# A change to a kernel

A Trainium2 kernel in raw Bass. Each change is traced through the code before it is run; then its result is given, and at the end why.

## The inputs

The reference program's inputs, by name, type and shape:

~~~text
x: float32 [6250, 256]
src: int32 [100000]
dst: int32 [100000]
L0_gnn_Wl1: float32 [256, 256]
L0_gnn_Wr1: float32 [256, 256]
L0_gnn_att1: float32 [4, 64]
L0_gnn_b1: float32 [256]
L0_gnn_Wl2: float32 [256, 256]
L0_gnn_Wr2: float32 [256, 256]
L0_gnn_att2: float32 [1, 256]
L0_gnn_b2: float32 [256]
L0_ffn_gate_w: float32 [256, 8]
L0_ffn_gate_b: float32 [8]
L0_ffn_w1: float32 [8, 256, 1024]
L0_ffn_b1: float32 [8, 1024]
L0_ffn_w2: float32 [8, 1024, 256]
L0_ffn_b2: float32 [8, 256]
~~~

## The kernel

This version passes the check below. Parts that the changes do not touch are left out, as marked.

~~~python
from contextlib import ExitStack
import concourse.bass as bass
from concourse import mybir
ALU = mybir.AluOpType
ACT = mybir.ActivationFunctionType
F32 = mybir.dt.float32
I32 = mybir.dt.int32
U32 = mybir.dt.uint32
BF16 = mybir.dt.bfloat16
AX = mybir.AxisListType
P = 128
N, D, E = 6250, 256, 100000
H1 = 4
NB = -(-N // P)
LAST = N - P * (NB - 1)
NPAD = NB * P
W = D + H1
EROWS = -(-E // P) + 2
ROWS = -(-E // P)
NG = 440
assert (ROWS + NB - 1 + NB) // 2 <= NG
NS = 2 * NG
Q = 110
# ... lines 24 to 27 left out
BIG = 1.0e30
EPS = 1e-5
NX, F = 8, 1024
CAP = -(-5 * N // (4 * NX))
SLOTS = 1024
ZROW = NX * SLOTS - 1
ECH = 125
assert E % ECH == 0
AUXW = 2 * H1 + 1
AW = D + AUXW
CH = 8
# ... lines 39 to 44 stand in the diff
        self.sem, self.n = sem, 0
    def __call__(self, ins):
        ins.then_inc(self.sem, 1)
        self.n += 1
        return self.n
def bcast_mid(ap, n):
    return ap.unsqueeze(1).broadcast_to([ap.shape[0], n, ap.shape[1]])
def bcast_last(ap, n):
    return ap.unsqueeze(len(ap.shape)).broadcast_to([*ap.shape, n])
# ... lines 54 to 62 left out
    def sem(self, name):
        self.sems.append(self.nc.alloc_semaphore(f"{self.name}_{name}"))
        return self.sems[-1]
    def sb(self, name, shape, dt=F32):
        return self.stack.enter_context(self.nc.sbuf_tensor(f"{self.name}_{name}", shape, dt))
def build(nc, x, src, dst, gnn, ffn, out):
    with ExitStack() as ctx:
        def sb(name, shape, dt=F32, stack=ctx):
            return stack.enter_context(nc.sbuf_tensor(name, shape, dt))
        def dram(name, shape, dt=F32):
            return nc.dram_tensor(name, shape, dt, kind="Internal").ap()
        T = {}
# ... lines 75 to 86 left out
        T["answers"] = dram("answers", (NX * SLOTS, D))
        T["psum"] = ctx.enter_context(nc.psum_tensor("psum", [P, 8, 512], F32))
        T["x"] = sb("x_res", [P, NB, D])
        T["ident"] = sb("ident", [P, P])
# ... lines 91 to 96 stand in the diff
            T["keep_s"] = sb("keep_s", [P, NG], F32, g)
            T["is_last"] = sb("is_last", [P, NS], F32, g)
            T["cut9"] = sb("cut9", [1, NC, 2, H1, CH + 1], F32, g)
            T["src_lane"] = sb("src_lane", [P, NS], I32, g)
# ... lines 101 to 113 left out
def staged(eng, total, slots, *stages):
# ... lines 115 to 127 left out
def make_tables(nc, ph, T, x, src, dst):
    sb, sem = ph.sb, ph.sem
# ... lines 130 to 152 left out
    sel = sb("sel", [Q, 6, GQ])
# ... lines 154 to 159 stand in the diff
    tab_i = sb("tab_i", [Q, GQ], I32)
    srcT_i = sb("srcT_i", [Q, TL], I32)
    dstT_i = sb("dstT_i", [Q, TL], I32)
# ... lines 163 to 170 left out
    x_loaded = sem("x_loaded")
    rows_stored = sem("rows_stored")
    const_done = sem("const_done")
    dve_done = sem("tables_dve")
# ... lines 175 to 177 left out
    tabs_stored = sem("tabs_stored")
# ... lines 179 to 188 stand in the diff
            def after(n):
                dve.wait_ge(dve_done, n)
            def link(ins):
                after(done(ins))
# ... lines 193 to 203 left out
            for b in range(1, NB):
                dve.wait_ge(dve_done, done.n - 1)
                done(dve.tensor_scalar(junk[:, b % 2], dst_f[:], float(P * b), 0.0, ALU.is_lt, ALU.add,
                                       accum_out=below[:, b:b + 1]))
# ... lines 208 to 221 left out
            done(dve.tensor_scalar(T["last_rows"][:], last_f[:], T["part"][:], None, ALU.add))
# ... lines 223 to 240 left out
            V_ROWS[0] = done.n
# ... lines 242 to 247 stand in the diff
            link(dve.tensor_copy(dstT[:], dstT_i[:]))
            g3 = lambda t: t[:].rearrange("q (g l) -> q g l", g=GQ)
            link(dve.tensor_tensor(g3(relT), g3(dstT), bcast_last(sel[:, 0, :], 2 * P), ALU.subtract))
# ... lines 251 to 253 left out
            link(dve.scalar_tensor_tensor(dstT[:], dstT[:], 1.0, valid[:], ALU.add, ALU.mult))
# ... lines 255 to 260 stand in the diff
            done(dve.scalar_tensor_tensor(is_last[:], cut[:, 1:], -1.0, valid[:], ALU.is_lt, ALU.mult))
            for c in range(2):
# ... lines 263 to 268 stand in the diff
                done(dve.tensor_copy(T["cut9"][0:1, :, c, :, 1:],
                                     per_chunk.unsqueeze(2).broadcast_to([1, NC, H1, CH])))
            for n in range(6):
                dve.wait_ge(turned, n + 1)
# ... lines 273 to 283 left out
        def _(pool):
# ... lines 285 to 295 left out
            pool.memset(T["eps"][:], EPS).then_inc(const_done, 1)
            pool.wait_ge(dve_done, V_ROWS[0])
            pool.wait_ge(rows_stored, 64)
            for j in range(J):
                for table, to in ((T["src_rows"], srcT_i), (T["dst_rows"], dstT_i)):
                    pool.indirect_dma_start(
# ... lines 302 to 307 stand in the diff
            sp.dma_start(src_i[:], src.rearrange("(p f) -> p f", p=ECH)).then_inc(in_loaded[1], 16)
            sp.wait_ge(const_done, 10)
            sp.dma_start(T["x"][:, 0:NB - 1, :], x[0:P * (NB - 1)].rearrange("(b p) d -> p b d", p=P)
                         ).then_inc(x_loaded, 16)
            sp.dma_start(T["x"][0:LAST, NB - 1, :], x[P * (NB - 1):N]).then_inc(x_loaded, 16)
# ... lines 313 to 350 left out
        def _(pe):
            pe.wait_ge(dve_done, V_BELOW[0])
            pe.matmul(psum[:, 0, 0:NB + 1], T["ones"][0:ECH, :], below[:], start=True, stop=True
                      ).then_inc(off_counted, 1)
            for n in range(6):
                pe.wait_ge(dve_done, V_TURN[0] if n < 2 else V_TURN[1])
                what = (srcT, relT, is_last)[n // 2]
                for j in range(4):
                    jj = 4 * (n % 2) + j
                    ins = pe.transpose(psum[:, 1 + n, j * P:j * P + Q], what[:, jj * P:(jj + 1) * P],
                                       T["ident"][0:Q, 0:Q])
                ins.then_inc(turned, 1)
def heads_of(ap, heads):
    return ap.rearrange("p (h c) -> p h c", h=heads)
def at_block(t, i):
    return t[:, bass.ds(i, 1), :].rearrange("p o f -> p (o f)")
# ... lines 367 to 577 stand in the diff
                for side, m in enumerate((w_l, w_r)):
                    for a in range(2):
                        sp.dma_start(w[:, a, side, 0:D], m[a * P:(a + 1) * P, :]).then_inc(weights_in, 16)
                sp.dma_start(att_row[:], att.rearrange("h c -> (h c)").partition_broadcast(P)).then_inc(weights_in, 16)
# ... lines 582 to 605 stand in the diff
    heads = H1 if layer == 0 else 1
    S = 3
    SLOTS_G = S * CH
    LEAD = 2 * CH + 2
    HG = heads * CH
    WIDE = D + 2 * heads + 1
    XR, R, HALF = 4, 8, 4
    TURN, SMALL, SUM = 4, 5, 6
# ... lines 614 to 616 left out
    index = sb("index", [P, S, 2 * CH], I32)
    rel_row = sb("rel_row", [P, 2, HALF * GL], BF16)
    pick = sb("pick", [P, 2, HALF * GL])
    xr = sb("xr", [P, XR, W])
    relu = sb("relu", [P, 2, 2, D])
    red = sb("red", [P, 2, 2, H1])
    att_row = sb("att_row", [P, D])
    att_relu = sb("att_relu", [P, D])
# ... lines 625 to 643 left out
    landed = [sem(f"landed{k}") for k in range(2 * CH)]
# ... lines 645 to 647 left out
    stored = [sem(f"stored{k}") for k in range(R)]
    att_in, att_done, index_done, turns = sem("att_in"), sem("att_done"), sem("index_done"), sem("turns")
    picked, mixed, relu_done, red_done = sem("picked"), sem("mixed"), sem("relu_done"), sem("red_done")
# ... lines 651 to 656 left out
    shift_done, end_done, exp_done, ex_back = sem("shift_done"), sem("end_done"), sem("exp_done"), sem("ex_back")
# ... lines 658 to 662 left out
    def chunk(k, n):
        return S * n + k // CH
# ... lines 665 to 670 left out
    with nc.Block() as block:
        @block.gpsimd
        def _(pool):
            def gather(i, k, n):
                c, kc, g = chunk(k, n), k // CH, k % CH
# ... lines 676 to 688 stand in the diff
            sp.dma_start(att_row[:], weights[2].rearrange("h c -> (h c)").partition_broadcast(P)).then_inc(att_in, 16)
            sp.sem_inc(picked, 2)
            sp.sem_inc(end_done, S)
# ... lines 692 to 703 left out
            def right_rows(i, k, n):
                row = sp.value_load(T["block_row_s"][0:1, bass.ds(i, 1)], min_val=0, max_val=NPAD - P)
                sp.wait_ge(mixed, i + 1 + SLOTS_G - XR)
                sp.dma_start(xr[:, k % XR, :], T["xr"][bass.ds(row, P), :]).then_inc(xr_in[k % XR], 16)
            def store(i, k, n):
                sp.wait_ge(totalled, i + R + 1)
# ... lines 710 to 716 stand in the diff
            def indices(i, k, n):
                act.wait_ge(mixed, i + CH)
                act.sem_inc(turns, 1)
                act.copy(index[:, k // CH, :], T["src_lane"][:, bass.ds(2 * i, 2 * CH)]).then_inc(index_done, 1)
            def one_hots(i, k, n):
                for t in range(2):
                    act.activation(apart[:, k % 2, t, :], T["lane"][:, 0, :], ACT.Abs, scale=-1.0,
                                   bias=T["rel_lane"][:, bass.ds(2 * i + t, 1)]).then_inc(apart_done, 1)
# ... lines 725 to 739 left out
            def exponentials(i, k, n):
                act.wait_ge(shift_done, 2 * chunk(k, n) + 3)
                act.activation(expd[:], shifted[:], ACT.Exp).then_inc(exp_done, 1)
# ... lines 743 to 768 left out
        def _(dve):
# ... lines 770 to 822 left out
            def maxima(i, k, n):
                c, kc = chunk(k, n), k // CH
                dve.wait_ge(carry_done, c + 1)
                dve.tensor_tensor_scan(prefix[:], cut[:, kc, 0:GL], psum[0:HG, TURN, 0:GL], carry[:, 0:1],
                                       ALU.add, ALU.max).then_inc(prefix_done, 1)
                dve.wait_ge(prefix_done, c + 1)
                dve.tensor_tensor_scan(highest[:, ::-1], cut[:, kc, 1:][:, ::-1], prefix[:, ::-1], carry[:, 1:2],
                                       ALU.add, ALU.max).then_inc(highest_done, 1)
# ... lines 831 to 841 left out
            def scale(i, k, n):
# ... lines 843 to 845 left out
                if k % CH in dve_scales:
                    dve.wait_ge(aux_done, 3 * chunk(k, n) + 3)
                    both = scale_slots(k)
                    rows = both[:, :, 0:D].rearrange("p t (h c) -> p t h c", h=heads)
                    dve.tensor_tensor(rows, rows, bcast_last(both[:, :, D:D + heads], D // heads), ALU.mult
                                      ).then_inc(scaled_dve, 1)
            def add(i, k, n):
# ... lines 853 to 859 stand in the diff
                                             ALU.mult, ALU.add).then_inc(totalled, 1)
                    return
                steps = 5 * chunk(k, n)
# ... lines 863 to 877 left out
        def _(pe):
# ... lines 879 to 946 left out
def experts(nc, T, ffn, out):
    with ExitStack() as stack:
        T["give"] = stack.enter_context(nc.sbuf_tensor("give", [P, NB], I32))
        T["take"] = stack.enter_context(nc.sbuf_tensor("take", [P, NB], I32))
# ... lines 951 to 957 left out
    sb, sem = ph.sb, ph.sem
    psum = T["psum"]
    gate_w, gate_b = ffn[0:2]
    stats = sb("stats", [P, NB, 6])
    mean_var = sb("mean_var", [P, NB, 2])
    rstd = sb("rstd", [P, 2, NB])
    token = sb("token", [P, NB, W])
    h = sb("h", [P, 2, D])
    hT = sb("hT", [P, 2, 2, P])
# ... lines 967 to 977 left out
    chain, stats_done, root_done = sem("chain"), sem("stats_done"), sem("root_done")
    h_ready, h_turned, turned_sb, kept_copy = sem("h_ready"), sem("h_turned"), sem("turned_sb"), sem("kept_copy")
    gated, logit_done, diff_done, exp_done = sem("gated"), sem("logit_done"), sem("diff_done"), sem("exp_done")
# ... lines 981 to 986 left out
            def link(ins):
                dve.wait_ge(chain, done(ins))
# ... lines 989 to 1056 left out
            def turn(i, k, n):
                pe.wait_ge(turned_sb, i + 1)
                pe.wait_ge(h_ready, i + 1)
                for a in range(2):
                    ins = pe.transpose(psum[:, k, a * P:(a + 1) * P], h[:, k, a * P:(a + 1) * P], T["ident"][:])
                ins.then_inc(h_turned, 1)
# ... lines 1063 to 1103 left out
def feed_forward(nc, ph, T, ffn):
    sb, sem = ph.sb, ph.sem
    psum = T["psum"]
    _, _, w1, b1, w2, b2 = ffn
    KF = F // P
    TT = -(-CAP // P)
# ... lines 1110 to 1128 left out
    turned, turned_sb, first, mid_done, second = (
        sem("turned"), sem("turned_sb"), sem("first"), sem("mid_done"), sem("second"))
# ... lines 1131 to 1137 stand in the diff
                body(2 * n + k, k, n)
    def tile_rows(t):
        return P if t < TT - 1 else REST
    with nc.Block() as block:
        @block.sync
        def _(sp):
# ... lines 1144 to 1146 left out
            def body(e, k, n):
                sp.wait_ge(second, TT * e + TT)
                sp.wait_ge(y_done, TT * e + TT)
                sp.dma_start(tok[:, k], T["tokens"][bass.ds(e * SLOTS, SLOTS), :].rearrange("(t p) w -> p t w", p=P)
                             ).then_inc(tok_in[k], 16)
                sp.dma_start(w1_s[:, k], w1[bass.ds(e, 1)].rearrange("o (a p) f -> p (o a) f", p=P)
                             ).then_inc(w1_in[k], 16)
                sp.dma_start(w2_s[:, k], w2[bass.ds(e, 1)].rearrange("o (c p) d -> p (o c) d", p=P)
                             ).then_inc(w2_in[k], 16)
            per_expert(sp, body)
        @block.tensor
        def _(pe):
            pe.sem_inc(second, 2 * TT)
# ... lines 1160 to 1175 stand in the diff
                        m = 2 * c + half
                        pe.wait_ge(mid_done, 2 * KF * e + m + 1)
                        for a in range(2):
# ... lines 1179 to 1184 stand in the diff
                    r = tile_rows(t)
                    pe.wait_ge(y_done, TT * e + t + 2 * TT - 1)
                    for c in range(KF):
# ... lines 1188 to 1202 stand in the diff
                for c in range(KF):
                    for half, (t0, size) in enumerate(HALVES):
# ... lines 1205 to 1210 stand in the diff
                                  y[0:tile_rows(t), t % 2, :]).then_inc(y_out[t % 2], 16)
# ... lines 1212 to 1223 stand in the diff
                    r, s, tile = tile_rows(t), t % 2, TT * e + t
# ... lines 1225 to 1227 left out
                    dve.wait_ge(second, tile + 2 * TT + 1)
# ... lines 1229 to 1232 left out
                    dve.wait_ge(y_steps, 7 * tile + 2)
# ... lines 1234 to 1240 stand in the diff
                    dve.sem_inc(y_steps, 1)
                    dve.copy_predicated(yt, fin, r1).then_inc(y_done, 1)
            per_expert(dve, body)
def gather(nc, ph, T, out):
    sb, sem = ph.sb, ph.sem
    SL = 7
# ... lines 1247 to 1249 left out
    added, stored = sem("added"), sem("stored")
    with nc.Block() as block:
        @block.gpsimd
        def _(pool):
            for i in range(NB):
                if i >= SL:
                    pool.wait_ge(added, i - SL + 1)
                pool.indirect_dma_start(
                    out=got[:, i % SL, :], out_offset=None, in_=T["answers"],
                    in_offset=bass.IndirectOffsetOnAxis(ap=T["take"][:, i:i + 1], axis=0),
                    bounds_check=NX * SLOTS - 1, oob_is_err=False).then_inc(got_in[i % SL], 16)
        @block.vector
        def _(dve):
            with dve.Fori(0, NB // SL) as n:
                for k in range(SL):
                    dve.wait_ge(got_in[k], 16 * (n + 1))
                    xi = at_block(T["x"], SL * n + k)
                    dve.tensor_tensor(xi, xi, got[:, k, :], ALU.add).then_inc(added, 1)
        @block.sync
        def _(sp):
            for n in range(NB // SL):
                last = n == NB // SL - 1
                full = SL - last
                sp.wait_ge(added, SL * n + SL)
                sp.dma_start(out[P * SL * n:P * (SL * n + full)].rearrange("(b p) d -> p b d", p=P),
                             T["x"][:, SL * n:SL * n + full, :]).then_inc(stored, 16)
            sp.dma_start(out[P * (NB - 1):N], T["x"][0:LAST, NB - 1, :]).then_inc(stored, 16)
            sp.wait_ge(stored, 16 * (NB // SL + 1))
# ... lines 1278 to 1295 left out
~~~

## The check

Each version is built for the chip and then run in the instruction-level simulator with its race detector on. The run must end, and the outputs must be finite and agree with the reference within bounds. A version can fail by a data race, a semaphore race, a deadlock, NaN or inf, wrong values, a read of memory that it has not written, or a refusal by the build. The simulator fills memory that was never written with NaN and refuses most reads of bytes that still belong to an earlier tile.

## Change 1, to the kernel above

~~~diff
--- before.py
+++ after.py
@@ -39,6 +39,8 @@
 NC = NG // CH
 GL = 2 * P
 assert NC * CH == NG
+BATCH = 7
+assert NB % BATCH == 0
 NOWHERE = 1 << 20
 class Mark:
     def __init__(self, sem):
@@ -91,6 +93,8 @@
         T["ones"] = sb("ones", [P, P])
         T["lane"] = sb("lane", [P, 2, P])
         T["eps"] = sb("eps", [P, 1])
+        T["mean"] = sb("mean", [P, NB])
+        T["rstd"] = sb("rstd", [P, NB])
         with ExitStack() as g:
             T["block_row_s"] = sb("block_row_s", [1, NG], I32, g)
             T["last_rows"] = sb("last_rows", [P, NB], I32, g)
@@ -154,6 +158,9 @@
     some = sb("some", [Q, 2, GQ])
     some_row = sb("some_row", [1, 2, NG])
     last_f = sb("last_f", [P, NB])
+    stats = sb("stats", [P, NB, 6])
+    mean_var = sb("mean_var", [P, NB, 2])
+    root = sb("root", [P, NB])
     cut = sb("cut", [Q, TL + 1])
     is_last = sb("is_last", [Q, TL])
     rows_s = sb("rows_s", [Q, J], I32)
@@ -179,10 +186,10 @@
     keys_back = sem("keys_back")
     tabs_back = sem("tabs_back")
     some_stored, some_back, cuts_stored = sem("some_stored"), sem("some_back"), sem("cuts_stored")
-    turned = sem("turned")
+    turned, root_done = sem("turned"), sem("root_done")
     psum = T["psum"]
     with nc.Block() as block:
-        V_BELOW, V_ROWS, V_TABS, V_KEYS, V_TURN = [0], [0], [0], [0], [0, 0]
+        V_BELOW, V_ROWS, V_TABS, V_KEYS, V_STATS, V_TURN = [0], [0], [0], [0], [0], [0, 0]
         @block.vector
         def _(dve):
             done = Mark(dve_done)
@@ -242,6 +249,10 @@
             link(dve.tensor_scalar(sel[:, 0, :], b_g[:], float(P), None, ALU.mult))
             done(dve.tensor_copy(tab_i[:], sel[:, 0, :]))
             V_TABS[0] = done.n
+            dve.wait_ge(x_loaded, 32)
+            for i in range(NB):
+                done(dve.bn_stats(stats[:, i, :], T["x"][:, i, :]))
+            after(done.n)
             dve.wait_ge(rows_gathered, 16 * 2 * J)
             done(dve.tensor_copy(srcT[:], srcT_i[:]))
             V_TURN[0] = done.n
@@ -255,6 +266,11 @@
             link(dve.tensor_scalar(keyx[:, 1:1 + TL], dstT[:], -1.0, None, ALU.add))
             V_KEYS[0] = done.n
             link(dve.memset(T["cut9"][:], -BIG))
+            for i in range(NB):
+                done(dve.bn_aggr(mean_var[:, i, :], stats[:, i, :]))
+            after(done.n)
+            done(dve.tensor_copy(T["mean"][:], mean_var[:, :, 0]))
+            V_STATS[0] = done.n
             dve.wait_ge(keys_back, 32)
             link(dve.tensor_tensor(cut[:], keyx[:, 0:TL + 1], keyx[:, 1:TL + 2], ALU.not_equal))
             link(dve.tensor_scalar(cut[:], cut[:], -BIG, None, ALU.mult))
@@ -263,6 +279,8 @@
                 done(dve.tensor_reduce(some[:, c, :], cut[:, c:TL + c].rearrange("q (g l) -> q g l", g=GQ),
                                        AX.X, ALU.min))
             V_TURN[1] = done.n
+            dve.wait_ge(root_done, 1)
+            done(dve.reciprocal(T["rstd"][:], root[:]))
             dve.wait_ge(some_back, 16)
             for c in range(2):
                 per_chunk = some_row[0:1, c, :].rearrange("o (c g) -> o c g", g=CH)[:, :, ::-1 if c else 1]
@@ -302,6 +320,10 @@
                         out=to[:, j * P:(j + 1) * P], out_offset=None, in_=table,
                         in_offset=bass.IndirectOffsetOnAxis(ap=rows_s[:, j:j + 1], axis=0),
                         bounds_check=EROWS - 1, oob_is_err=False).then_inc(rows_gathered, 16)
+        @block.scalar
+        def _(act):
+            act.wait_ge(dve_done, V_STATS[0])
+            act.activation(root[:], mean_var[:, :, 1], ACT.Sqrt, bias=T["eps"][:]).then_inc(root_done, 1)
         @block.sync
         def _(sp):
             sp.dma_start(dst_i[:], dst.rearrange("(p f) -> p f", p=ECH)).then_inc(in_loaded[0], 16)
@@ -367,211 +389,246 @@
 def nodes(nc, ph, T, gnn, phase):
     sb, sem = ph.sb, ph.sem
     psum = T["psum"]
+    SLOTS, R = 2 * BATCH, BATCH
     merging, projecting = phase > 0, phase < 2
     heads = H1 if phase == 0 else 1
     old = H1 if phase == 1 else 1
-    h = sb("h", [P, 2, D])
-    stats = sb("stats", [P, NB, 6])
-    mean_var = sb("mean_var", [P, NB, 2])
-    rstd = sb("rstd", [P, 2, NB])
     if projecting:
         w_l, w_r, att, _ = gnn[phase]
+        h = sb("h", [P, 2, D])
         w = sb("w", [P, 2, 2, W])
         att_row = sb("att_row", [P, D])
         att_lin = sb("att_lin", [P, D])
         att_relu = sb("att_relu", [P, D])
         w_att = sb("w_att", [P, 4, D])
         hT = sb("hT", [P, 2, 2, P])
-        proj = sb("proj", [P, 2, 2, W])
+        proj = sb("proj", [P, R, 2, W])
         m_self = sb("m_self", [P, 2, W])
         r_self = sb("r_self", [P, 2, D])
         red = sb("red", [P, 2, H1])
     if merging:
         bias = gnn[phase - 1][3]
         bias_row = sb("bias_row", [P, D])
-        sums = sb("sums", [P, NB, AW])
-        sm = sb("sm", [P, 8, NB, old])
-        own, va, vb, v, e_pos, e_neg, e_exp = (
-            sb(n, [P, 2, D]) for n in ("own", "va", "vb", "v", "e_pos", "e_neg", "e_exp"))
-        wa, wb = sm[:, 5], sm[:, 6]
-    weights_in, sums_in = sem("weights_in"), sem("sums_in")
-    chain, chain_pool = sem("chain"), sem("chain_pool")
-    stats_done, exp_ready, exp_done, wts_ready = sem("stats_done"), sem("exp_ready"), sem("exp_done"), sem("wts_ready")
-    w_ready = sem("w_ready")
+        index = sb("index", [P, 2, BATCH], I32)
+        sums = sb("sums", [P, SLOTS, AW])
+        sm = sb("sm", [P, 7, NB, old])
+        own = sb("own", [P, R, D])
+        va, vb, v, e_pos, e_neg, e_exp = (sb(n, [P, 2, D]) for n in ("va", "vb", "v", "e_pos", "e_neg", "e_exp"))
+        me, mm, d1, d2, den, wa, wb = (sm[:, n] for n in range(7))
+    weights_in, chain, w_ready = sem("weights_in"), sem("chain"), sem("w_ready")
+    sums_in = [sem(f"sums_in{k}") for k in range(2)]
+    index_done, max_steps, exp_ready, exp_done, den_steps, wts_ready = (
+        sem("index_done"), sem("max_steps"), sem("exp_ready"), sem("exp_done"), sem("den_steps"), sem("wts_ready"))
     h_ready, h_turned, turned_sb = sem("h_ready"), sem("h_turned"), sem("turned_sb")
     projected, xl_copied, xr_copied = sem("projected"), sem("xl_copied"), sem("xr_copied")
-    m_done, relu_done, red_done, self_done = sem("m_done"), sem("relu_done"), sem("red_done"), sem("self_done")
-    a_done, b_done, b_steps, v_ready, elu_steps = sem("a_done"), sem("b_done"), sem("b_steps"), sem("v_ready"), sem("elu_steps")
-    x_done = sem("x_done")
-    out_l = [sem(f"xl_out{k}") for k in range(2)]
-    out_r = [sem(f"xr_out{k}") for k in range(2)]
-    own_in = [sem(f"own_in{k}") for k in range(2)]
+    m_done, red_done, self_done = sem("m_done"), sem("red_done"), sem("self_done")
+    a_done, b_done, b_steps, v_ready, elu_steps = (
+        sem("a_done"), sem("b_done"), sem("b_steps"), sem("v_ready"), sem("elu_steps"))
+    x_done, turns = sem("x_done"), sem("turns")
+    out_l = [sem(f"xl_out{k}") for k in range(R)]
+    out_r = [sem(f"xr_out{k}") for k in range(R)]
+    own_in = [sem(f"own_in{k}") for k in range(R)]
     n_weights = 5 * projecting + merging
+    def use(k, n):
+        return SLOTS // R * n + k // R
+    def batch(k, n):
+        return SLOTS // BATCH * n + k // BATCH
+    def batches(body):
+        return lambda i, k, n: body(i, k, n, BATCH) if k % BATCH == 0 else None
     with nc.Block() as block:
         @block.vector
         def _(dve):
-            done = Mark(chain)
-            def link(ins):
-                dve.wait_ge(chain, done(ins))
-            if phase == 0:
-                for i in range(NB):
-                    done(dve.bn_stats(stats[:, i, :], T["x"][:, i, :]))
-                dve.wait_ge(chain, done.n)
-                for i in range(NB):
-                    dve.bn_aggr(mean_var[:, i, :], stats[:, i, :]).then_inc(stats_done, 1)
-                dve.wait_ge(exp_done, 1)
-                link(dve.reciprocal(rstd[:, 1, :], rstd[:, 0, :]))
+            steps = Mark(chain)
             if merging:
                 dve.sem_inc(v_ready, 2)
-                dve.sem_inc(a_done, 2)
-                dve.wait_ge(sums_in, 16 * NB)
-                me, mm, d1, d2, den, _, _, t = (sm[:, n] for n in range(8))
-                own_l = T["self_logits"][:, :, 0:old]
-                link(dve.tensor_scalar(t, sums[:, :, D + 2 * old:D + 2 * old + 1].broadcast_to([P, NB, old]), -1.0, BIG,
-                                       ALU.add, ALU.mult))
-                link(dve.tensor_tensor(me, sums[:, :, D + old:D + 2 * old], t, ALU.add))
-                link(dve.tensor_tensor(mm, me, own_l, ALU.max))
-                dve.tensor_tensor(d1, me, mm, ALU.subtract).then_inc(exp_ready, 1)
-                dve.tensor_tensor(d2, own_l, mm, ALU.subtract).then_inc(exp_ready, 1)
-                dve.wait_ge(exp_done, 2)
-                link(dve.tensor_tensor(den, sums[:, :, D:D + old], d1, ALU.mult))
-                link(dve.tensor_tensor(den, den, d2, ALU.add))
-                link(dve.reciprocal(t, den))
-                dve.tensor_tensor(wa, d1, t, ALU.mult).then_inc(wts_ready, 1)
-                dve.tensor_tensor(wb, d2, t, ALU.mult).then_inc(wts_ready, 1)
-                dve.wait_ge(wts_ready, 2)
+                dve.sem_inc(a_done, R)
+                dve.wait_ge(weights_in, 16 * n_weights)
             if projecting:
+                dve.sem_inc(m_done, R)
                 dve.wait_ge(weights_in, 16 * n_weights)
-                done(dve.tensor_scalar(att_relu[:], att_row[:], 0.8, None, ALU.mult))
-                link(dve.tensor_scalar(att_lin[:], att_row[:], 0.2, None, ALU.mult))
-                link(dve.memset(w[:, :, :, D:], 0.0))
-                link(dve.tensor_tensor(w_att[:], w[:, :, :, 0:D].rearrange("p a b c -> p (a b) c"),
-                                       bcast_mid(att_lin[:], 4), ALU.mult))
+                steps(dve.tensor_scalar(att_relu[:], att_row[:], 0.8, None, ALU.mult))
+                steps(dve.tensor_scalar(att_lin[:], att_row[:], 0.2, None, ALU.mult))
+                steps(dve.memset(w[:, :, :, D:], 0.0))
+                dve.wait_ge(chain, steps.n)
+                dve.wait_ge(chain, steps(dve.tensor_tensor(
+                    w_att[:], w[:, :, :, 0:D].rearrange("p a b c -> p (a b) c"), bcast_mid(att_lin[:], 4), ALU.mult)))
                 for a in range(4):
                     dve.tensor_reduce(w[:, a // 2, a % 2, D:D + heads], heads_of(w_att[:, a, :], heads),
                                       AX.X, ALU.add).then_inc(w_ready, 1)
+            def maxima(i, k, n, count):
+                b, these, slots = batch(k, n), bass.ds(i, count), slice(k, k + count)
+                own_l = T["self_logits"][:, these, 0:old]
+                dve.wait_ge(sums_in[k // BATCH], 16 * BATCH * (n + 1))
+                dve.tensor_scalar(me[:, these], sums[:, slots, D + 2 * old:D + 2 * old + 1].broadcast_to([P, count, old]),
+                                  -1.0, BIG, ALU.add, ALU.mult).then_inc(max_steps, 1)
+                dve.wait_ge(max_steps, 3 * b + 1)
+                dve.tensor_tensor(me[:, these], me[:, these], sums[:, slots, D + old:D + 2 * old], ALU.add
+                                  ).then_inc(max_steps, 1)
+                dve.wait_ge(max_steps, 3 * b + 2)
+                dve.tensor_tensor(mm[:, these], me[:, these], own_l, ALU.max).then_inc(max_steps, 1)
+                dve.wait_ge(max_steps, 3 * b + 3)
+                dve.tensor_tensor(d1[:, these], me[:, these], mm[:, these], ALU.subtract).then_inc(exp_ready, 1)
+                dve.tensor_tensor(d2[:, these], own_l, mm[:, these], ALU.subtract).then_inc(exp_ready, 1)
+            def merge_weights(i, k, n, count):
+                b, these, slots = batch(k, n), bass.ds(i, count), slice(k, k + count)
+                dve.wait_ge(exp_done, 2 * b + 2)
+                dve.tensor_tensor(den[:, these], sums[:, slots, D:D + old], d1[:, these], ALU.mult
+                                  ).then_inc(den_steps, 1)
+                dve.wait_ge(den_steps, 3 * b + 1)
+                dve.tensor_tensor(den[:, these], den[:, these], d2[:, these], ALU.add).then_inc(den_steps, 1)
+                dve.wait_ge(den_steps, 3 * b + 2)
+                dve.sem_inc(turns, 1)
+                dve.reciprocal(mm[:, these], den[:, these]).then_inc(den_steps, 1)
+                dve.wait_ge(den_steps, 3 * b + 3)
+                dve.tensor_tensor(wa[:, these], d1[:, these], mm[:, these], ALU.mult).then_inc(wts_ready, 1)
+                dve.tensor_tensor(wb[:, these], d2[:, these], mm[:, these], ALU.mult).then_inc(wts_ready, 1)
             def normalised(i, k, n):
                 dve.wait_ge(h_turned, i + 1)
-                dve.tensor_scalar(h[:, k, :], at_block(T["x"], i), mean_var[:, bass.ds(i, 1), 0],
-                                  rstd[:, 1, bass.ds(i, 1)], ALU.subtract, ALU.mult).then_inc(h_ready, 1)
+                dve.tensor_scalar(h[:, k % 2, :], at_block(T["x"], i), T["mean"][:, bass.ds(i, 1)],
+                                  T["rstd"][:, bass.ds(i, 1)], ALU.subtract, ALU.mult).then_inc(h_ready, 1)
             def merged(i, k, n):
-                dve.tensor_tensor(heads_of(va[:, k, :], old), heads_of(at_block(sums, i)[:, 0:D], old),
+                s = k % 2
+                dve.wait_ge(wts_ready, 2 * batch(k, n) + 2)
+                dve.tensor_tensor(heads_of(va[:, s, :], old), heads_of(sums[:, k, 0:D], old),
                                   bcast_last(at_block(wa, i), D // old), ALU.mult).then_inc(a_done, 1)
-                if phase == 1:
-                    dve.wait_ge(elu_steps, 3 * i + 3)
+                dve.wait_ge(elu_steps, 3 * i + 3)
                 dve.wait_ge(b_done, i + 1)
-                dve.wait_ge(a_done, i + 3)
-                dve.tensor_tensor(v[:, k, :], va[:, k, :], vb[:, k, :], ALU.add).then_inc(v_ready, 1)
+                dve.wait_ge(a_done, i + 1 + R)
+                dve.tensor_tensor(v[:, s, :], va[:, s, :], vb[:, s, :], ALU.add).then_inc(v_ready, 1)
             def joined(i, k, n):
+                s = k % 2
                 dve.wait_ge(elu_steps, 3 * i + 9)
                 dve.wait_ge(h_turned, i + 1)
-                dve.scalar_tensor_tensor(h[:, k, :], e_exp[:, k, :], -1.0, e_pos[:, k, :], ALU.add, ALU.add
+                dve.scalar_tensor_tensor(h[:, s, :], e_exp[:, s, :], -1.0, e_pos[:, s, :], ALU.add, ALU.add
                                          ).then_inc(h_ready, 1)
+            def merged_alone(i, k, n):
+                s = k % 2
+                dve.wait_ge(wts_ready, 2 * batch(k, n) + 2)
+                dve.wait_ge(own_in[k % R], 16 * (use(k, n) + 1))
+                dve.scalar_tensor_tensor(vb[:, s, :], own[:, k % R, :], at_block(wb, i), bias_row[:],
+                                         ALU.mult, ALU.add).then_inc(a_done, 1)
+                dve.wait_ge(a_done, i + 1 + R)
+                dve.scalar_tensor_tensor(v[:, s, :], sums[:, k, 0:D], at_block(wa, i), vb[:, s, :],
+                                         ALU.mult, ALU.add).then_inc(v_ready, 1)
             def onto_x(i, k, n):
                 dve.wait_ge(v_ready, i + 3)
-                dve.tensor_tensor(at_block(T["x"], i), at_block(T["x"], i), v[:, k, :], ALU.add).then_inc(x_done, 1)
+                dve.tensor_tensor(at_block(T["x"], i), at_block(T["x"], i), v[:, k % 2, :], ALU.add
+                                  ).then_inc(x_done, 1)
+            def own_sum(i, k, n):
+                dve.wait_ge(xl_copied, i + 3)
+                dve.wait_ge(xr_copied, i + 3)
+                dve.tensor_tensor(m_self[:, k % 2, :], proj[:, k % R, 0, :], proj[:, k % R, 1, :], ALU.add
+                                  ).then_inc(m_done, 1)
             def own_logits(i, k, n):
-                dve.wait_ge(m_done, i + 3)
-                dve.scalar_tensor_tensor(r_self[:, k, :], m_self[:, k, 0:D], 0.0, att_relu[:], ALU.max, ALU.mult
-                                         ).then_inc(relu_done, 1)
-                dve.wait_ge(self_done, i + 1)
-                dve.wait_ge(relu_done, i + 1)
-                dve.tensor_reduce(red[:, k, 0:heads], heads_of(r_self[:, k, :], heads), AX.X, ALU.add
-                                  ).then_inc(red_done, 1)
+                s = k % 2
+                dve.wait_ge(m_done, i + 1 + R)
+                for g in range(heads):
+                    cols = slice(g * (D // heads), (g + 1) * (D // heads))
+                    ins = dve.scalar_tensor_tensor(r_self[:, s, cols], m_self[:, s, cols], 0.0, att_relu[:, cols],
+                                                   ALU.max, ALU.mult, accum_out=red[:, s, g:g + 1])
+                ins.then_inc(red_done, 1)
+                dve.wait_ge(red_done, i + 1)
+                dve.tensor_tensor(at_block(T["self_logits"], i)[:, 0:heads], red[:, s, 0:heads],
+                                  m_self[:, s, D:D + heads], ALU.add).then_inc(self_done, 1)
             if phase == 0:
-                staged(dve, NB, 2, (2, normalised), (0, own_logits))
+                staged(dve, NB, SLOTS, (2, normalised), (0, own_sum), (0, own_logits))
             elif phase == 1:
-                staged(dve, NB, 2, (3, merged), (2, joined), (0, own_logits))
+                staged(dve, NB, SLOTS, (8, batches(maxima)), (5, batches(merge_weights)), (3, merged), (2, joined),
+                       (0, own_sum), (0, own_logits))
             else:
-                staged(dve, NB, 2, (1, merged), (0, onto_x))
+                staged(dve, NB, SLOTS, (7, batches(maxima)), (4, batches(merge_weights)), (1, merged_alone),
+                       (0, onto_x))
         @block.scalar
         def _(act):
-            if phase == 0:
-                act.wait_ge(stats_done, NB)
-                act.activation(rstd[:, 0, :], mean_var[:, :, 1], ACT.Sqrt, bias=T["eps"][:]).then_inc(exp_done, 1)
-            if merging:
+            if phase == 1:
                 act.sem_inc(elu_steps, 6)
-                act.wait_ge(exp_ready, 2)
-                for d in (2, 3):
-                    act.activation(sm[:, d], sm[:, d], ACT.Exp).then_inc(exp_done, 1)
+            if projecting:
+                for credited in out_l + out_r:
+                    act.sem_inc(credited, 16)
+            def exponentials(i, k, n, count):
+                these = bass.ds(i, count)
+                for which, d in enumerate((d1, d2)):
+                    act.wait_ge(exp_ready, 2 * batch(k, n) + 1 + which)
+                    act.sem_inc(turns, 1)
+                    act.activation(d[:, these], d[:, these], ACT.Exp).then_inc(exp_done, 1)
             def elu(i, k, n):
+                s = k % 2
                 act.wait_ge(h_ready, i)
                 act.wait_ge(v_ready, i + 3)
-                act.activation(e_neg[:, k, :], v[:, k, :], ACT.Relu, scale=-1.0).then_inc(elu_steps, 1)
-                act.activation(e_pos[:, k, :], v[:, k, :], ACT.Relu).then_inc(elu_steps, 1)
+                act.activation(e_neg[:, s, :], v[:, s, :], ACT.Relu, scale=-1.0).then_inc(elu_steps, 1)
+                act.activation(e_pos[:, s, :], v[:, s, :], ACT.Relu).then_inc(elu_steps, 1)
                 act.wait_ge(elu_steps, 3 * i + 7)
-                act.activation(e_exp[:, k, :], e_neg[:, k, :], ACT.Exp, scale=-1.0).then_inc(elu_steps, 1)
+                act.activation(e_exp[:, s, :], e_neg[:, s, :], ACT.Exp, scale=-1.0).then_inc(elu_steps, 1)
             def turned_copy(i, k, n):
                 act.wait_ge(projected, 2 * i + 2)
                 act.wait_ge(h_turned, i + 3)
-                act.copy(hT[:, k].rearrange("p a f -> p (a f)"), psum[:, k, 0:D]).then_inc(turned_sb, 1)
+                act.copy(hT[:, k % 2].rearrange("p a f -> p (a f)"), psum[:, k % 2, 0:D]).then_inc(turned_sb, 1)
             def projections(i, k, n):
                 for side, (stored, copied) in enumerate(((out_l, xl_copied), (out_r, xr_copied))):
-                    act.wait_ge(stored[k], 16 * n)
+                    act.wait_ge(stored[k % R], 16 * (use(k, n) + 1))
                     act.wait_ge(m_done, i + 1)
                     act.wait_ge(projected, 2 * i + 5 + side)
-                    act.copy(proj[:, k, side, :], psum[:, 2 + 2 * side + k, 0:W]).then_inc(copied, 1)
+                    act.copy(proj[:, k % R, side, :], psum[:, 2 + 2 * side + k % 2, 0:W]).then_inc(copied, 1)
             if phase == 0:
-                staged(act, NB, 2, (1, turned_copy), (0, projections))
+                staged(act, NB, SLOTS, (1, turned_copy), (0, projections))
             elif phase == 1:
-                staged(act, NB, 2, (1, turned_copy), (0, projections), (3, elu))
+                staged(act, NB, SLOTS, (1, turned_copy), (0, projections), (7, batches(exponentials)), (3, elu))
+            else:
+                staged(act, NB, SLOTS, (0, batches(exponentials)))
         @block.tensor
         def _(pe):
             def turn(i, k, n):
                 pe.wait_ge(turned_sb, i + 1)
                 pe.wait_ge(h_ready, i + 1)
                 for a in range(2):
-                    ins = pe.transpose(psum[:, k, a * P:(a + 1) * P], h[:, k, a * P:(a + 1) * P], T["ident"][:])
+                    ins = pe.transpose(psum[:, k % 2, a * P:(a + 1) * P], h[:, k % 2, a * P:(a + 1) * P],
+                                       T["ident"][:])
                 ins.then_inc(h_turned, 1)
             def project(i, k, n):
                 pe.wait_ge(turned_sb, i + 3)
                 for side, copied in enumerate((xl_copied, xr_copied)):
                     pe.wait_ge(copied, i + 1)
                     for a in range(2):
-                        ins = pe.matmul(psum[:, 2 + 2 * side + k, 0:W], hT[:, k, a, :], w[:, a, side, :],
+                        ins = pe.matmul(psum[:, 2 + 2 * side + k % 2, 0:W], hT[:, k % 2, a, :], w[:, a, side, :],
                                         start=a == 0, stop=a == 1)
                     ins.then_inc(projected, 1)
             if projecting:
                 for credited, slots in ((h_turned, 2), (turned_sb, 2), (xl_copied, 2), (xr_copied, 2), (projected, 4)):
                     pe.sem_inc(credited, slots)
                 pe.wait_ge(w_ready, 4)
-                staged(pe, NB, 2, (1, turn), (0, project))
+                staged(pe, NB, SLOTS, (1, turn), (0, project))
         @block.gpsimd
         def _(pool):
-            if projecting:
-                pool.sem_inc(m_done, 2)
-                pool.sem_inc(self_done, 2)
-            if merging:
-                for i in range(NB):
+            def fetch_sums(i, k, n, count):
+                half = k // BATCH
+                if not isinstance(n, int) or n > 0:
+                    pool.wait_ge(sums_in[half], 16 * BATCH * n)
+                    pool.wait_ge(v_ready, i + 3 - BATCH - 1)
+                pool.sem_inc(turns, 1)
+                pool.tensor_copy(index[:, half, 0:count], T["last_rows"][:, bass.ds(i, count)]
+                                 ).then_inc(index_done, 1)
+                pool.wait_ge(index_done, batch(k, n) + 1)
+                for j in range(count):
+                    pool.sem_inc(turns, 1)
                     pool.indirect_dma_start(
-                        out=sums[:, i, :], out_offset=None, in_=T["totals"],
-                        in_offset=bass.IndirectOffsetOnAxis(ap=T["last_rows"][:, i:i + 1], axis=0),
-                        bounds_check=NG * P - 1, oob_is_err=False).then_inc(sums_in, 16)
-                pool.sem_inc(b_steps, 2)
+                        out=sums[:, k + j, :], out_offset=None,
+                        in_=T["totals"], in_offset=bass.IndirectOffsetOnAxis(ap=index[:, half, j:j + 1], axis=0),
+                        bounds_check=NG * P - 1, oob_is_err=False).then_inc(sums_in[half], 16)
+            def own_part(i, k, n):
+                s = k % 2
+                pool.wait_ge(wts_ready, 2 * batch(k, n) + 2)
+                pool.wait_ge(v_ready, i + 1)
+                pool.wait_ge(own_in[k % R], 16 * (use(k, n) + 1))
+                pool.tensor_tensor(heads_of(vb[:, s, :], old), heads_of(own[:, k % R, :], old),
+                                   bcast_last(at_block(wb, i), D // old), ALU.mult).then_inc(b_steps, 1)
+                pool.wait_ge(b_steps, i + 1 + R)
+                pool.tensor_tensor(vb[:, s, :], vb[:, s, :], bias_row[:], ALU.add).then_inc(b_done, 1)
+            if phase == 1:
+                pool.sem_inc(b_steps, R)
                 pool.wait_ge(weights_in, 16 * n_weights)
-                pool.wait_ge(wts_ready, 2)
-            def own_part(i, k, n):
-                pool.wait_ge(v_ready, i + 1)
-                pool.wait_ge(own_in[k], 16 * (n + 1))
-                pool.tensor_tensor(heads_of(vb[:, k, :], old), heads_of(own[:, k, :], old),
-                                   bcast_last(at_block(wb, i), D // old), ALU.mult).then_inc(b_steps, 1)
-                pool.wait_ge(b_steps, i + 3)
-                pool.tensor_tensor(vb[:, k, :], vb[:, k, :], bias_row[:], ALU.add).then_inc(b_done, 1)
-            def own_sum(i, k, n):
-                pool.wait_ge(self_done, i + 1)
-                pool.wait_ge(xl_copied, i + 3)
-                pool.wait_ge(xr_copied, i + 3)
-                pool.tensor_tensor(m_self[:, k, :], proj[:, k, 0, :], proj[:, k, 1, :], ALU.add).then_inc(m_done, 1)
-            def own_end(i, k, n):
-                pool.wait_ge(red_done, i + 1)
-                pool.tensor_tensor(at_block(T["self_logits"], i)[:, 0:heads], red[:, k, 0:heads],
-                                   m_self[:, k, D:D + heads], ALU.add).then_inc(self_done, 1)
-            if phase == 0:
-                staged(pool, NB, 2, (1, own_sum), (0, own_end))
-            elif phase == 1:
-                staged(pool, NB, 2, (5, own_part), (1, own_sum), (0, own_end))
-            else:
-                staged(pool, NB, 2, (0, own_part))
+                staged(pool, NB, SLOTS, (11, batches(fetch_sums)), (4, own_part))
+            elif phase == 2:
+                staged(pool, NB, SLOTS, (SLOTS, batches(fetch_sums)))
         @block.sync
         def _(sp):
             if projecting:
@@ -582,24 +639,24 @@
             if merging:
                 sp.dma_start(bias_row[:], bias.partition_broadcast(P)).then_inc(weights_in, 16)
             def load(i, k, n):
-                sp.wait_ge(b_steps, i + 1)
-                sp.dma_start(own[:, k, :], T["xl"][bass.ds(i * P, P), 0:D]).then_inc(own_in[k], 16)
+                sp.wait_ge(b_steps if phase == 1 else a_done, i + 1)
+                sp.dma_start(own[:, k % R, :], T["xl"][bass.ds(i * P, P), 0:D]).then_inc(own_in[k % R], 16)
             def store(i, k, n):
                 sp.wait_ge(xl_copied, i + 3)
-                sp.dma_start(T["xl"][bass.ds(i * P, P), :], proj[:, k, 0, :]).then_inc(out_l[k], 16)
+                sp.dma_start(T["xl"][bass.ds(i * P, P), :], proj[:, k % R, 0, :]).then_inc(out_l[k % R], 16)
                 sp.wait_ge(xr_copied, i + 3)
-                sp.dma_start(T["xr"][bass.ds(i * P, P), :], proj[:, k, 1, :]).then_inc(out_r[k], 16)
+                sp.dma_start(T["xr"][bass.ds(i * P, P), :], proj[:, k % R, 1, :]).then_inc(out_r[k % R], 16)
             if phase == 0:
-                staged(sp, NB, 2, (0, store))
+                staged(sp, NB, SLOTS, (0, store))
             elif phase == 1:
-                staged(sp, NB, 2, (5, load), (0, store))
+                staged(sp, NB, SLOTS, (6, load), (0, store))
             else:
-                staged(sp, NB, 2, (0, load))
+                staged(sp, NB, SLOTS, (0, load))
             if projecting:
-                for k in range(2):
-                    uses = NB // 2 + (k == 0)
-                    sp.wait_ge(out_l[k], 16 * uses)
-                    sp.wait_ge(out_r[k], 16 * uses)
+                for k in range(R):
+                    uses = (NB - k + R - 1) // R
+                    sp.wait_ge(out_l[k], 16 * (uses + 1))
+                    sp.wait_ge(out_r[k], 16 * (uses + 1))
 def edges(nc, ph, T, weights, layer):
     sb, sem = ph.sb, ph.sem
     psum = T["psum"]
@@ -676,13 +733,15 @@
                 if g == 0:
                     pool.wait_ge(index_done, c + 1)
                 pool.wait_ge(summed, i + 1)
+                pool.wait_ge(mixed, i + 1 + SLOTS_G - CH)
                 for t in range(2):
-                    pool.wait_ge(landed[2 * g + t], 16 * c)
                     pool.sem_inc(turns, 1)
                     pool.indirect_dma_start(
                         out=xg[:, 2 * k + t, 0:W], out_offset=None, in_=T["xl"],
                         in_offset=bass.IndirectOffsetOnAxis(ap=index[:, kc, 2 * g + t:2 * g + t + 1], axis=0),
                         bounds_check=NPAD - 1, oob_is_err=False).then_inc(landed[2 * g + t], 16)
+            for credited in stored:
+                pool.sem_inc(credited, 16)
             staged(pool, NG, SLOTS_G, (0, gather))
         @block.sync
         def _(sp):
@@ -710,7 +769,7 @@
                 sp.dma_start(T["totals"][bass.ds(P * i, P), :], total[:, k % R, :]).then_inc(stored[k % R], 16)
             staged(sp, NG, SLOTS_G, (LEAD + 7, rel_rows), (LEAD + 5, right_rows), (14, begins(cut_rows)), (0, store))
             for k in range(R):
-                sp.wait_ge(stored[k], 16 * NG // R)
+                sp.wait_ge(stored[k], 16 * NG // R + 16)
         @block.scalar
         def _(act):
             act.sem_inc(over_done, 2)
@@ -853,7 +912,7 @@
                 keep = T["keep_s"][:, bass.ds(i, 1)]
                 sum_, old, new = psum[:, SUM + k % 2, :], total[:, (k - 1) % R], total[:, k % R]
                 dve.wait_ge(summed, i + SLOTS_G + 1)
-                dve.wait_ge(stored[k % R], 16 * (S * n + k // CH))
+                dve.wait_ge(stored[k % R], 16 * (chunk(k, n) + 1))
                 dve.wait_ge(totalled, i + R)
                 if k % CH:
                     dve.scalar_tensor_tensor(new[:, 0:WIDE], old[:, 0:WIDE], keep, sum_[:, 0:WIDE],
@@ -1131,7 +1190,6 @@
     y_steps, y_done = sem("y_steps"), sem("y_done")
     y_out = [sem(f"y_out{k}") for k in range(2)]
     BIGGEST = 3.4028234663852886e38
-    PIECES = 4 * 1
     def per_expert(eng, body):
         with eng.Fori(0, NX // 2) as n:
             for k in range(2):
@@ -1160,16 +1218,17 @@
             pe.wait_ge(bias_in, 32)
             pe.transpose(psum[:, 0, 0:NX * KF], b1_rows[:], T["ident"][0:NX * KF, 0:NX * KF]).then_inc(b1_turned, 1)
             pe.wait_ge(b1_ready, 1)
-            def body(e, k, n):
+            def turn(e, k, n):
                 pe.wait_ge(tok_in[k], 16 * (n + 1))
                 for piece in range(4):
                     a, t0 = piece // 2, piece % 2 * 4
-                    pe.wait_ge(turned_sb, 4 * e + piece)
+                    pe.wait_ge(turned_sb, 4 * e + piece + 1)
                     for t in range(4):
                         ins = pe.transpose(psum[:, piece % 2, t * P:(t + 1) * P], tok[:, k, t0 + t, a * P:(a + 1) * P],
                                            T["ident"][:])
                     ins.then_inc(turned, 1)
-                pe.wait_ge(turned_sb, 4 * e + 4)
+            def first_products(e, k, n):
+                pe.wait_ge(turned_sb, 4 * e + 6)
                 pe.wait_ge(w1_in[k], 16 * (n + 1))
                 for c in range(KF):
                     for half, (t0, size) in enumerate(HALVES):
@@ -1179,6 +1238,7 @@
                             ins = pe.matmul(psum[:, 2 + half, 0:size], w1_s[:, k, a, c * P:(c + 1) * P],
                                             tT[:, k, a, t0:t0 + size], start=a == 0, stop=a == 1)
                         ins.then_inc(first, 1)
+            def second_products(e, k, n):
                 pe.wait_ge(mid_done, 2 * KF * e + 2 * KF + 2)
                 pe.wait_ge(w2_in[k], 16 * (n + 1))
                 for t in range(TT):
@@ -1188,15 +1248,17 @@
                         ins = pe.matmul(psum[0:r, 4 + t % 2, 0:D], mid[:, c, t * P:t * P + r], w2_s[:, k, c, :],
                                         start=c == 0, stop=c == KF - 1)
                     ins.then_inc(second, 1)
-            per_expert(pe, body)
+            staged(pe, NX, 2, (0, first_products), (1, turn), (0, second_products))
         @block.scalar
         def _(act):
             act.sem_inc(mid_done, 2)
-            def body(e, k, n):
+            act.sem_inc(turned_sb, 2)
+            def turned_copies(e, k, n):
                 for piece in range(4):
                     a, t0 = piece // 2, piece % 2 * 4
                     act.wait_ge(turned, 4 * e + piece + 1)
                     act.copy(tT[:, k, a, t0 * P:(t0 + 4) * P], psum[:, piece % 2, :]).then_inc(turned_sb, 1)
+            def hidden(e, k, n):
                 act.copy(b1_now[:, k, :], at_block(b1_s, e)).then_inc(b1_picked, 1)
                 act.wait_ge(b1_picked, e + 1)
                 act.wait_ge(second, TT * e + 2 * TT)
@@ -1205,6 +1267,7 @@
                         act.wait_ge(first, 2 * KF * e + 2 * c + half + 1)
                         act.activation(mid[:, c, t0:t0 + size], psum[:, 2 + half, 0:size], ACT.Relu,
                                        bias=b1_now[:, k, c:c + 1]).then_inc(mid_done, 1)
+            def store(e, k, n):
                 for t in range(TT):
                     act.wait_ge(y_done, TT * e + t + 2 * TT + 1)
                     act.dma_start(T["answers"][bass.ds(e * SLOTS + t * P, tile_rows(t)), :],
@@ -1212,12 +1275,14 @@
             act.wait_ge(b1_turned, 1)
             act.copy(b1_s[:].rearrange("p e c -> p (e c)"), psum[:, 0, 0:NX * KF]).then_inc(b1_ready, 1)
             act.wait_ge(b1_ready, 1)
-            per_expert(act, body)
+            staged(act, NX, 2, (0, hidden), (1, turned_copies), (0, store))
             for s in range(2):
-                act.wait_ge(y_out[s], 16 * NX * TT // 2)
+                act.wait_ge(y_out[s], 16 * NX * TT // 2 + 16)
         @block.vector
         def _(dve):
             dve.sem_inc(y_done, 2 * TT)
+            for s in range(2):
+                dve.sem_inc(y_out[s], 16)
             dve.wait_ge(bias_in, 32)
             def body(e, k, n):
                 for t in range(TT):
@@ -1234,7 +1299,7 @@
                     dve.tensor_scalar(fin, r1, 0.0, 0.0, ALU.mult, ALU.is_equal).then_inc(y_steps, 1)
                     dve.tensor_scalar(fx, r1, -BIGGEST, -1.0e4, ALU.is_lt, ALU.mult).then_inc(y_steps, 1)
                     dve.tensor_scalar(r0, r1, BIGGEST, 1.0e4, ALU.is_gt, ALU.mult).then_inc(y_steps, 1)
-                    dve.wait_ge(y_out[s], 16 * (TT // 2 * e + t // 2))
+                    dve.wait_ge(y_out[s], 16 * (TT // 2 * e + t // 2 + 1))
                     dve.wait_ge(y_steps, 7 * tile + 5)
                     dve.tensor_tensor(yt, fx, r0, ALU.add).then_inc(y_steps, 1)
                     dve.wait_ge(y_steps, 7 * tile + 6)
~~~

### Trace

1. The hunks in order.
- Constants: `BATCH = 7`, with an assert on `NB % BATCH`.
- `build`: `T["mean"]`, `T["rstd"]`, [P, 49] each.
- `make_tables`: `stats`, `mean_var`, `root`, `root_done`, `V_STATS`; `bn_stats`/`bn_aggr` and a reciprocal on Vector; a Sqrt on Scalar.
- `nodes`: SLOTS 14, R 7; batched `sums` gathers, `index`, merge weights per batch, `proj`/`own` rings of seven; `own_sum` and the self logits move from Pool to Vector; `merged_alone` for phase 2; credits on `out_l`, `out_r`, `a_done`, `b_steps`, `m_done`.
- `edges`: the `landed` wait in `gather` becomes a `mixed` wait; `stored` gets a credit of 16.
- `feed_forward`: bodies split and `staged`; credits on `turned_sb` and `y_out`.

2. Constants. NB = ceil(6250/128) = 49 = 7·7, so the assert holds. `staged` is left out. It already ran 49 items over 2 slots and 440 over 24 with leads above 24, so remainders and leads beyond one round are used in the passing file.

3. Statistics. Does `bn_stats` read x before it is loaded? `dve.wait_ge(x_loaded, 32)` covers both printed loads, 16 each. They follow `sp.wait_ge(const_done, 10)`, and the removed phase 0 code read the same padded block. `after(done.n)` follows all 49 `bn_stats`, and another follows the `bn_aggr` loop before the copy to `T["mean"]`. Scalar waits `V_STATS[0]`; the vector body is traced first, as the use of `V_ROWS` in gpsimd shows. The `eps` memset increments `const_done`; whether it is within the ten counted is in left-out lines. `reciprocal` waits `root_done` 1. Scalar waits only on Vector's earlier mark, so no cycle exists.

4. Space. Permanent growth is 392 bytes. In `nodes`, `sums` falls from 49·265·4 = 51940 to 14·265·4 = 14840 bytes, while `proj` rises from 4160 to 14560 and `own` from 2048 to 7168. In phases 1 and 2 the total shrinks.

5. Gathers, phase 1. Fetch runs at i = 0, 7, 14, ... with lead 11. i = 0 and 7 lie in the prologue with integer n = 0 and skip the waits. i = 14 (k = 0, n = 1) waits `sums_in[0]` at 112 and `v_ready` at 14+3−8 = 9. The credit is 2, so v 0 to 6 are done, and these follow the reads of slots 0 to 6 by `merged`. i = 42 (n = 3, half 0) needs 336 and `v_ready` 37, so v 34 is done. `index[:, half]` is reused after the same `sums_in` wait. `maxima` waits 112·(n+1), the whole batch.

6. Can that wait deadlock? Fetch 14 sits at pool step 3, after `own_part(6)` at step 2. v(6) is Vector's step 3 and needs `own_part(6)`, elu through 4 and merge weights of batch 0. `merge_weights(7)` at Vector step 2 needs `exponentials(7)` at Scalar step 0, which needs `maxima(7)` at Vector step −1 and earlier projections. `maxima(14)` comes at Vector step 6, after fetch 14 at pool step 3. Fetch 21 at pool step 10 needs v(13), Vector step 10, fed by `own_part(13)` at pool step 9. No cycle. On SP, `load(t+6)` needs b_steps t+7, less 7: the own part of t−1, already past.

7. Merge weights. Batch b: `max_steps` 3b+1..3b+3, `exp_ready` 2b+1 and 2b+2, `exp_done` 2b+2, `den_steps` 3b+1..3b+3, `wts_ready` 2b+2. For b = 0 and b = 6 (19..21, 13/14, 14) the increments match. `mm` is overwritten by the reciprocal only after `exp_done`, hence after both subtractions read it. Columns of `sm` are never reused.

8. Rings. `use` = 2n + k//7. Item 0 waits `out_l[0]` 16, the credit. Item 7 waits 32, one store. Item 48 (k = 6, n = 3, use 6) waits 112. SP ends on 16·8 = 128, seven stores and the credit. `m_done` i+1 less 7 gives own sums through i−7, the slot's last reader. `own` is reloaded after `b_steps` (phase 1) or `a_done` (phase 2) i+1 less 7, again item i−7.

9. Phase 1 reads and writes `T["xl"]`. Could `store(i)` overwrite rows that `load(i)` still reads? The store needs the projection of i, which needs h, v, `own_part` and `own_in` of i. Ordered.

10. Self logits on Vector. `own_sum(i)` rewrites `m_self[:, k % 2]`, read by the last add of i−2, and nothing waits `self_done`. Is that open? `own_logits(i-1)` waits `red_done` i, raised by an instruction behind that add on Vector. The Trainium skill's PSUM page calls the VectorE queue strict FIFO, and its VectorE page has the next operation start only when the pipe is empty, unless it is not held, while warning that a same-engine read-after-write needs a semaphore. Here the waits are present: `m_done` i+1+7 before `m_self` is read, and `red_done` before `red` is read. Only the last of four heads increments, so heads 0 to 2 rest on that FIFO. `accum_out` on `scalar_tensor_tensor` with a final multiply must sum; the skill does not say.

11. Phase 2. `merged_alone` uses `at_block(wb, i)`, [P, 1] since old = 1. `bias_row` is covered by `weights_in`. `vb` of i−2 is read before `onto_x(i-2)` passes `v_ready`, which precedes `merged_alone(i)`. Fetch 14 at pool step 0 waits v(6), which Vector reaches at step 5, before `maxima(14)` at step 7.

12. Edges. `mixed` i+1+24−8: the context line for `xr` (i+1+24−4, ring 4) implies a credit of 24, so mixing through i−8 is done. `landed[2g+t]` recurs every 8 items, so its previous gather has landed and been used. Mixing of i needs only gathers up to i, so no cycle. `stored`: add at chunk c waits 16(c+1); the end waits 880+16 for 55 stores and the credit. Consistent.

13. Feed-forward. `turn` waits 4e+piece+1 less 2: copies through piece−2 of the same bank, right. `first_products` waits 4e+6, all four copies. `turned_copies(t+1)` overwrites `tT` read by first(t−1), whose results `hidden(t-1)` already awaited. PE order first(t), turn(t+1), second(t) meets Scalar's hidden(t), copies(t+1), store(t) without a loop. tok of t+1 needs second(t−1) and y of t−1, both earlier. CAP = 977, TT = 8: `y_out` last wait for e = 7, t = 7 is 16·(28+3+1) = 512, against the credit and 31 stores; the final count is 512+16. Bank 0's bias transpose is read before `b1_ready`.

14. Forecast. The counts traced close. The riskiest new access is the reuse of `m_self` and `red` on Vector, closed by `dve.wait_ge(red_done, i + 1)` of the preceding item together with FIFO order. What stays unsettled is the summing of `accum_out`, the unseen `staged` and the left-out count of `const_done`. A pass is the likelier result.

Verdict before the run: it passes the check (chance of passing: 75 in 100).

### Result

The version passed the check.

## Why change 1 passed

A near version deadlocked:

~~~text
DeadlockException: Deadlock detected!
simulate(): machine quiescent with 9 timeline(s) still parked — deadlock:
  Core 0: PL waits for DVE, DVE waits for PL.
  The program has branches, so an instruction said to be still to come may never run.
  Core 0: PL is stuck at I-10090 (EventSemaphore, just before kernel.py:608): nodes1_v_ready (Sem123) is 6 and must be >= 9. DVE I-8016 (TensorTensor, kernel.py:497) adds 1 on each pass of its loop, and DVE is stuck in that loop at I-8126; 31 more instructions would add to it.
[cut]
~~~

From that version to this one:

~~~diff
--- before.py
+++ after.py
@@ -534,5 +534,5 @@
                 staged(dve, NB, SLOTS, (2, normalised), (0, own_sum), (0, own_logits))
             elif phase == 1:
-                staged(dve, NB, SLOTS, (9, batches(maxima)), (6, batches(merge_weights)), (3, merged), (2, joined),
+                staged(dve, NB, SLOTS, (8, batches(maxima)), (5, batches(merge_weights)), (3, merged), (2, joined),
                        (0, own_sum), (0, own_logits))
             else:
@@ -627,5 +627,5 @@
                 pool.sem_inc(b_steps, R)
                 pool.wait_ge(weights_in, 16 * n_weights)
-                staged(pool, NB, SLOTS, (SLOTS, batches(fetch_sums)), (4, own_part))
+                staged(pool, NB, SLOTS, (11, batches(fetch_sums)), (4, own_part))
             elif phase == 2:
                 staged(pool, NB, SLOTS, (SLOTS, batches(fetch_sums)))
~~~

It holds because, in phase 1, Pool issues the own parts that a gather depends on before it parks on that gather's wait.

`fetch_sums` for i = 14 runs `pool.wait_ge(v_ready, i + 3 - BATCH - 1)`, that is 9: the credit of 2 plus v 0 to 6. Each v needs `dve.wait_ge(b_done, i + 1)`, which Pool's own `own_part` raises. With `(11, batches(fetch_sums)), (4, own_part)`, fetch 14 falls at Pool step 3 and `own_part(6)` at step 2, so everything needed from Pool is already issued. Fetch 21 at step 10 likewise follows `own_part(13)` at step 9.

The near version had `(SLOTS, batches(fetch_sums))`, so fetch 14 came at step 0, ahead of `own_part(4)`. Only own parts 0 to 3 had been issued. The message agrees: `nodes1_v_ready` is 6, which is 2 + 4, and must be 9, with Pool and Vector waiting on each other. That Vector was parked on `b_done` is likely, since the message names the engine but not the semaphore. By the same count a lead of 12 would hang too (not run). The repair also cut Vector's leads from 9 and 6 to 8 and 5; neither change was run alone.

The rule comes from the code and the message: an in-order queue must not wait on work that needs an instruction behind it in that queue. The pass shows nothing about the chip.

The trace in hindsight. Step 6 decided it: it set fetch 14 at Pool step 3 against `own_part(6)` at step 2, and fetch 21 at step 10 against `own_part(13)` at step 9. Step 14 named the `m_self` reuse as riskiest, whereas the near run failed on the Pool leads, which by count have no step to spare.

Steps 2, 5, 6, 11, 13 and 14, among others, rested on the unseen `staged`, and step 3 on the unseen count of `const_done`. The simulator pass settles, for its check, that `accum_out` gave acceptable sums and that the remainder trips of `staged` worked.

To carry over. When a prefetch with a slot-reuse wait is moved into a staged loop, compute the step at which that wait is issued and check that every instruction on the same queue that the awaited count depends on is issued before it.
